# A change to a kernel

A Trainium2 kernel in raw Bass. Each change is traced through the code before it is run; then its result is given, and at the end why.

## The inputs

From the reference program:

~~~python
kernel_name = 'mk_xattn_ffn_d2_seqx_r4_91e8bc'
~~~

The reference program's inputs, by name, type and shape:

~~~text
x: float32 [4, 512, 512]
ctx_1024: float32 [4, 512, 256]
L0_xattn_in_proj_w: float32 [512, 256]
L0_xattn_conv_w: float32 [512, 1, 4]
L0_xattn_conv_b: float32 [512]
L0_xattn_x_proj_w: float32 [48, 512]
L0_xattn_dt_proj_w: float32 [512, 16]
L0_xattn_dt_proj_b: float32 [512]
L0_xattn_A_log: float32 [512, 16]
L0_xattn_D: float32 [512]
L0_ffn_Wr: float32 [512, 32]
L0_ffn_Wg: float32 [32, 512, 352]
L0_ffn_Wu: float32 [32, 512, 352]
L0_ffn_Wd: float32 [32, 352, 512]
L0_ffn_Wsg: float32 [512, 1408]
L0_ffn_Wsu: float32 [512, 1408]
L0_ffn_Wsd: float32 [1408, 512]
L0_ffn_Wse: float32 [512, 1]
L1_xattn_Wq: float32 [512, 512]
L1_xattn_bq: float32 [512]
L1_xattn_Wk: float32 [256, 512]
L1_xattn_bk: float32 [512]
L1_xattn_Wv: float32 [256, 512]
L1_xattn_bv: float32 [512]
L1_xattn_Wkv_dca: float32 [256, 1024]
L1_xattn_bkv_dca: float32 [1024]
L1_xattn_qn_w: float32 [32]
L1_xattn_qn_b: float32 [32]
L1_xattn_kn_w: float32 [32]
L1_xattn_kn_b: float32 [32]
L1_xattn_kn_dca_w: float32 [32]
L1_xattn_kn_dca_b: float32 [32]
L1_xattn_Wo: float32 [512, 512]
L1_xattn_bo: float32 [512]
L1_ffn_router_w: float32 [512, 32]
L1_ffn_router_bias: float32 [32]
L1_ffn_w_gate: float32 [32, 512, 256]
L1_ffn_w_up: float32 [32, 512, 256]
L1_ffn_w_down: float32 [32, 256, 512]
L1_ffn_sw_gate: float32 [512, 512]
L1_ffn_sw_up: float32 [512, 512]
L1_ffn_sw_down: float32 [512, 512]
~~~

## The kernel

This version passes the check below. Parts that the changes do not touch are left out, as marked.

~~~python
from contextlib import ExitStack
import numpy as np
import concourse.bass as bass
from concourse import mybir
F32 = mybir.dt.float32
BF16 = mybir.dt.bfloat16
I32 = mybir.dt.int32
ALU = mybir.AluOpType
ACT = mybir.ActivationFunctionType
AX_X = mybir.AxisListType.X
P = 128
B, S, H = 4, 512, 512
T = B * S
NT = T // P
TB = S // P
KH = H // P
# ... lines 17 to 21 left out
E = 32
# ... lines 23 to 27 left out
HALF = P // 2
# ... lines 29 to 37 left out
GROUPS_HELD = 6
# ... lines 39 to 49 left out
def bc(ap, axis, n):
    u = ap.unsqueeze(axis)
    shape = list(u.shape)
    shape[axis] = n
    return u.to_broadcast(shape)
def hold(eng, sem, value, held):
# ... lines 56 to 63 stand in the diff
        return self.ctx.enter_context(self.nc.psum_tensor(name, shape, F32))
    def sem(self, name):
        self.sems.append(self.nc.alloc_semaphore(name))
        return self.sems[-1]
    def sem0(self, name):
        self.from0.append(self.sem(name))
        return self.from0[-1]
# ... lines 71 to 83 stand in the diff
    c["ones_bf"] = pl.sb("ones_bf", [P, P], BF16)
    c["before_bf"] = pl.sb("before_bf", [P, P], BF16)
    c["slot0"] = pl.sb("slot0", [P, E])
# ... lines 87 to 90 left out
    c["held"] = pl.sem("held")
    with ExitStack() as ctx, nc.Block() as block:
        own = lambda name, shape, dt=F32: ctx.enter_context(nc.sbuf_tensor(name, shape, dt))
# ... lines 94 to 97 left out
        def _(pool):
# ... lines 99 to 103 left out
            pool.iota(idx_i[:, :], [[CAP, E]], base=1, channel_multiplier=0).then_inc(filled, 1)
            pool.iota(tile_i[:, :], [[1, 3]], base=0, channel_multiplier=3).then_inc(filled, 1)
# ... lines 106 to 111 left out
        def _(dve):
# ... lines 113 to 115 left out
            dve.tensor_reduce(c["stack"][:, :], c["ident"][:, :].rearrange("p (q e) -> p e q", e=E), AX_X, ALU.add)\
               .then_inc(cast, 1)
            dve.tensor_copy(c["slot0"][:, :], idx_i[:, :]).then_inc(cast, 1)
# ... lines 119 to 126 stand in the diff
        w_in = pl.sb("w_in", [P, KC, H])
        w_xp = pl.sb("w_xp", [P, KH, XD])
        w_dt = pl.sb("w_dt", [RK, H])
# ... lines 130 to 146 left out
        w1 = pl.sb("w1", [P, TB, S])
        gate = pl.sb("gate", [P, TB, S])
# ... lines 149 to 154 left out
        ve = pl.sb("ve", [P, NT])
        rs = pl.sb("rs", [P, NT])
# ... lines 157 to 160 left out
        sem = {n: pl.sem0("m_" + n) for n in (
            "win", "weights", "xin", "ctxin", "pad", "aexp", "aneg", "diag", "inproj", "xpadc", "conv", "u", "xproj",
            "xdc", "bcout", "bcin0", "bcin1", "bcin2", "bcin3", "dtmm", "abs", "relu", "exp", "onep", "corr", "ln",
            "soft", "dtsum", "dt", "du", "dA", "dBu", "scan", "hc", "dterm", "sum", "stats", "ve", "rs", "nb", "gate", "yz",
            "tr", "xadd", "zfill", "tap", "tapped")}
        bcin = [sem[f"bcin{q}"] for q in range(RING)]
        n_zero = NSLOT0 // P
        flat = "p t s -> p (t s)"
        half = lambda h: slice(h * HB, (h + 1) * HB)
# ... lines 170 to 175 stand in the diff
                def context(b):
                    sp.dma_start(ctxT[:, :, :], I["ctxT"][:, b * S:(b + 1) * S].rearrange("(k p) n -> p k n", p=P))\
                      .then_inc(sem["ctxin"], 16)
# ... lines 179 to 190 left out
                sp.dma_start(w_in[:, :, :], I["in_projT"].rearrange("(k p) n -> p k n", p=P)).then_inc(sem["win"], 16)
# ... lines 192 to 213 left out
            def _(pool):
# ... lines 215 to 223 left out
                pool.wait_ge(sem["ve"], 1)
                pool.tensor_tensor(rs[:, :], ve[:, :], c["minus_half"][:, 0:NT], ALU.pow).then_inc(sem["rs"], 1)
# ... lines 226 to 240 left out
            def _(act):
# ... lines 242 to 262 left out
                def gates(b):
                    act.wait_ge(sem["nb"], 1)
                    act.wait_ge(sem["rs"], 1)
                    if b > 0:
                        act.wait_ge(sem["tr"], TB * b)
                    for t in range(TB):
                        j = b * TB + t
                        act.activation(gate[:, t, :], x[:, j, :], ACT.Silu, scale=rs[:, j:j + 1],
                                       bias=nb[:, j:j + 1]).then_inc(sem["gate"], 1)
# ... lines 272 to 291 left out
                def past_one(b):
                    for t in range(TB):
                        act.wait_ge(sem["exp"], TB * b + t + 1)
                        act.activation(w1[:, t, :], e1[:, t, :], ACT.Identity, bias=one[:, 0:1]).then_inc(sem["onep"], 1)
# ... lines 296 to 299 left out
                def added(b, ts):
                    for t in ts:
                        act.wait_ge(sem["tr"], TB * b + t + 1)
                        act.activation(x[:, b * TB + t, :], ps_w[:, t % 2, :], ACT.Copy).then_inc(sem["xadd"], 1)
# ... lines 304 to 358 left out
            def _(dve):
# ... lines 360 to 385 left out
                        dve.bn_stats(st[:, j, :], x[:, j, :]).then_inc(sem["stats"], 1)
                    dve.wait_ge(sem["stats"], NT)
                    for j in range(NT):
                        dve.bn_aggr(mv[:, j, :], st[:, j, :]).then_inc(sem["stats"], 1)
                    dve.wait_ge(sem["stats"], 2 * NT)
                    dve.tensor_scalar(ve[:, :], mv[:, :, 1], LN_EPS, None, ALU.add).then_inc(sem["ve"], 1)
                def offsets():
                    dve.wait_ge(sem["rs"], 1)
# ... lines 394 to 420 left out
                        dve.wait_ge(sem["gate"], TB * b + t + 1)
                        dve.wait_ge(sem["sum"], 2 * (NST * (b + 1) - 1) + t // HB + 1)
                        dve.tensor_tensor(gate[:, t, :], ps_y[:, t, :], gate[:, t, :], ALU.mult).then_inc(sem["yz"], 1)
                def added(b, ts):
                    for t in ts:
                        dve.wait_ge(sem["tr"], TB * b + t + 1)
                        xt = x[:, b * TB + t, :]
                        dve.tensor_tensor(xt, ps_w[:, t % 2, :], xt, ALU.add).then_inc(sem["xadd"], 1)
# ... lines 429 to 470 left out
            def _(pe):
# ... lines 472 to 478 left out
                            pe.wait_ge(sem["xadd"], TB * (b - 1))
# ... lines 480 to 515 left out
                def turned(b, ls):
                    for lt in ls:
                        pe.wait_ge(sem["yz"], TB * (b + 1))
                        if lt >= 2:
                            pe.wait_ge(sem["xadd"], TB * b + lt - 1)
                        elif b < B - 1:
                            pe.wait_ge(sem["dt"], TB * (b + 2))
                        else:
                            pe.wait_ge(sem["xadd"], TB * b)
# ... lines 525 to 534 left out
                        i.then_inc(sem["tr"], 1)
# ... lines 536 to 553 left out
                pe.wait_ge(sem["win"], 16)
# ... lines 555 to 590 left out
def select(dve, pause, step, ts, vals, m8, k, W, seg, gt, eq, cnt, cum):
    flat = "p t e -> p (t e)"
    at = slice(ts[0], ts[-1] + 1)
    gt, eq, cum, seg, cnt = gt[:, at, :], eq[:, at, :], cum[:, at, :], seg[:, at, :], cnt[:, at]
# ... lines 595 to 599 left out
    step(dve.tensor_tensor(gt, vals, kth, ALU.is_gt), wait=False)
    step(dve.tensor_tensor(eq, vals, kth, ALU.is_equal))
    step(dve.tensor_reduce(cnt, gt, AX_X, ALU.add), wait=False)
    step(dve.tensor_tensor_scan(cum.rearrange(flat), seg.rearrange(flat), eq.rearrange(flat), 0.0, ALU.mult, ALU.add))
# ... lines 604 to 607 left out
def write_slots(pool, D, route, n, reach):
# ... lines 609 to 612 left out
    pool.indirect_dma_start(D["xs1"][:, :], bass.IndirectOffsetOnAxis(route["scat"][:, t, k:k + 1], 0),
                            route["xn"][:, t, 0:H + 2 * K1 + 1], None, bounds_check=NSLOT1 - 1, oob_is_err=False)\
        .then_inc(written[n % LANES1], 16)
def route_stage(nc, c, I, D, x, L, route, ahead=None, out=None):
    K, FS = (K0, FS0) if L == 0 else (K1, FS1)
    FC = FS // P
    NR = E + 1 if L == 0 else E
    R = f"r{L}_"
    slots = D["xs0"] if L == 0 else D["xs1"]
    nslot = NSLOT0 if L == 0 else NSLOT1
# ... lines 623 to 630 stand in the diff
        wu = sb("wu", [P, KH, FS]) if L == 1 else route["wu"]
        wd = sb("wd", [P, FC, H])
        if L == 0:
            xn, xnT = route["xn"], route["xnT"]
        else:
            xn = route["xn"]
            xnT = sb("xnT", [P, B, KH, S])
        h = sb("h", [P, FC, S])
        sg = sb("sg", [P, 2, S])
        if L == 0:
            st = sb("st", [P, TB, 6])
            mv = sb("mv", [P, 2, TB, 2])
            ve = sb("ve", [P, 2, TB])
            rs = sb("rs", [P, 2, TB])
# ... lines 645 to 656 left out
        sel = sb("sel", [P, NT, E])
        hit = sb("hit", [P, TB, K, E])
        cum = hit[:, :, :, :].rearrange("p t k e -> p (t k) e")[:, 0:NT, :]
        pos = sb("pos", [P, NT, E])
# ... lines 661 to 664 left out
        gate = sb("gate", [P, NT])
        tk = sb("tk", [P, TB, K])
        token_i = sb("token_i", [P, NT], I32)
        seg = sb("seg", [P, NT, E])
        seg_t = sb("seg_t", [P, E, NT], BF16)
        few = seg[:, 0:2 * TB, :].rearrange("p (a t) e -> p a t e", a=2)
        if L == 1:
            bias = route["bias"]
            seg8 = sb("seg8", [P, NT, GR])
            sb_ = pos
# ... lines 675 to 692 left out
        lgT = [v[:, :, :].rearrange("p t e -> p (t e)") for v in (pos, sel)] if L == 0 else [sg[:, i, :] for i in range(2)]
        sem = {n: pl.sem(R + n) for n in (
            "win", "winfirst", "wdin", "wrin", "stats", "ve", "rs", "xn", "tr", "xnT", "logits", "lgT", "back", "lg", "centred", "score", "gate",
            "chain", "sel", "pos", "idx", "idx0", "g", "u", "sg", "h", "down", "xadd", "eid", "eidout", "iota", "ones", "seg", "xout", "ahead")}
        LANES = 4
        written = [pl.sem0(R + f"written{lane}") for lane in range(LANES)] if L == 0 else route["written"]
        tiled = "(k p) n -> p k n"
# ... lines 700 to 706 stand in the diff
                if L == 0:
                    sp.dma_start(wr[:, :, :], I["wr0"].rearrange(tiled, p=P)).then_inc(sem["wrin"], 16)
                for which, (f0, f1) in enumerate(parts):
                    for w, name in ((wg, "wsg"), (wu, "wsu")):
                        sp.dma_start(w[:, :, f0:f1], I[f"{name}{L}"][:, f0:f1].rearrange(tiled, p=P)).then_inc(win[which], 16)
                sp.dma_start(wd[:, :, :], I[f"wsd{L}"].rearrange(tiled, p=P)).then_inc(sem["wdin"], 16)
                if L == 0:
                    A, W, loads = route["A"], route["W"], [0]
                    def load(dst, src):
                        sp.dma_start(dst, src).then_inc(sem["ahead"], 16)
                        loads[0] += 1
                    for b in range(B):
                        sp.wait_ge(sem["xadd"], 1 + TB * (b + 1))
                        sp.dma_start(D["x0"][b * S:(b + 1) * S, :].rearrange("(t p) h -> p t h", p=P),
                                     x[:, b * TB:(b + 1) * TB, :]).then_inc(sem["xout"], 16)
                        if b == 0:
# ... lines 723 to 729 left out
                            sp.wait_ge(sem["xout"], 1 + 16)
                            load(A["wkd"], I["wkvd"][:, 0:H].rearrange(tiled, p=P))
                            load(A["wvd"], I["wkvd"][:, H:].rearrange(tiled, p=P))
                        if b == 1:
                            sp.wait_ge(sem["u"], 1 + 2 * FC)
                            load(A["wq"], I["wq"].rearrange(tiled, p=P))
                            sp.wait_ge(sem["xout"], 1 + 32)
# ... lines 737 to 740 left out
                        if b == 2:
# ... lines 742 to 746 left out
                            sp.wait_ge(sem["xout"], 1 + 48)
                            load(A["ctxT"], I["ctxT"][:, 0:S].rearrange(tiled, p=P))
                    sp.wait_ge(sem["xout"], 1 + 16 * B)
                    sp.wait_ge(sem["ahead"], 1 + 16 * loads[0])
                else:
# ... lines 752 to 754 left out
                    sp.wait_ge(sem["eid"], 1 + 1)
                    sp.dma_start(D["expert"].rearrange("(p a) o -> p (a o)", a=3), tei[:, :]).then_inc(sem["eidout"], 16)
                    for e in range(AHEAD):
                        expert_weights(sp, I, ahead, e, e, sem["ahead"])
                    for b in range(B):
                        sp.wait_ge(sem["xadd"], 1 + TB * (b + 1))
                        sp.dma_start(out[b * S:(b + 1) * S, :].rearrange("(t p) h -> p t h", p=P),
                                     x[:, b * TB:(b + 1) * TB, :]).then_inc(route["stored"], 16)
                    sp.wait_ge(sem["eidout"], 1 + 16)
                    sp.wait_ge(sem["ahead"], 1 + 48 * AHEAD)
            @block.gpsimd
            def _(pool):
                pool.memset(seg[:, :, :], 1.0).then_inc(sem["ones"], 1)
                pool.memset(seg_t[:, :, :], 1.0).then_inc(sem["ones"], 1)
                if L == 1:
                    pool.memset(seg8[:, :, :], 1.0).then_inc(sem["ones"], 1)
                pool.wait_ge(sem["ones"], 1 + 2 + L)
                pool.memset(seg[:, :, 0], 0.0).then_inc(sem["seg"], 1)
                pool.memset(seg_t[:, :, 0], 0.0).then_inc(sem["seg"], 1)
                if L == 1:
                    pool.memset(seg8[:, :, 0], 0.0).then_inc(sem["seg"], 1)
                pool.iota(token_i[:, :], [[P, NT]], base=1, channel_multiplier=1).then_inc(sem["iota"], 1)
                for b in range(B if L == 0 else 0):
                    pool.wait_ge(sem["ve"], 1 + b + 1)
                    pool.tensor_tensor(rs[:, b % 2, :], ve[:, b % 2, :], c["minus_half"][:, 0:TB], ALU.pow).then_inc(sem["rs"], 1)
                if L == 0:
                    for t in range(NT):
                        pool.wait_ge(sem["idx"], 1 + t // TB + 1)
# ... lines 783 to 791 left out
                else:
                    for n in range(EARLY):
                        if n < TB * K and n % K == 0:
                            pool.wait_ge(sem["idx0"], 1 + n // K + 1)
                        if n == TB * K:
                            pool.wait_ge(sem["idx"], 1 + B - 1)
                        write_slots(pool, D, route, n, 2)
            @block.scalar
            def _(act):
                def turned(b):
                    for t in range(b * TB, (b + 1) * TB):
                        act.wait_ge(sem["tr"], 1 + t + 1)
                        act.activation(xnT[:, b, :, (t % TB) * P:(t % TB + 1) * P],
                                       ps_t[:, t % 2, :].rearrange("p (k s) -> p k s", s=P), ACT.Copy).then_inc(sem["xnT"], 1)
                def row_logits(b):
                    act.wait_ge(sem["logits"], 1 + b + 1)
                    if b >= 2:
                        act.wait_ge(sem["back"], 1 + b - 1)
                    top = NR if L == 0 else P
                    act.activation(lgT[b % 2][0:top, :], ps_l[b % 2][0:top, :], ACT.Copy).then_inc(sem["lgT"], 1)
                def scores(b):
                    act.wait_ge(sem["back"], 1 + b + 1)
                    back = ps_l[b % 2][:, 0:TB * NR].rearrange("p (t e) -> p t e", e=NR)
                    if L == 0:
                        act.activation(lgs[:, b * TB:(b + 1) * TB, :], back, ACT.Copy).then_inc(sem["lg"], 1)
                    else:
                        act.activation(sc[:, b * TB:(b + 1) * TB, :], back, ACT.Sigmoid).then_inc(sem["lg"], 1)
                def gated(b, f):
# ... lines 820 to 825 left out
                    act.activation(sg[:, f % 2, :], ps_g[:, f % 2, :], ACT.Silu).then_inc(sem["sg"], 1)
# ... lines 827 to 837 left out
                    act.wait_ge(sem["lg"], 1 + B)
                    act.activation(gate[:, :], lgs[:, :, E], ACT.Sigmoid).then_inc(sem["gate"], 1)
                    act.wait_ge(sem["centred"], 1 + 1)
                    act.activation(sc[:, :, :], sc[:, :, :], ACT.Exp).then_inc(sem["score"], 1)
# ... lines 842 to 845 left out
            def _(dve):
                done = [0]
                def step(ins, wait=True):
                    ins.then_inc(sem["chain"], 1)
                    done[0] += 1
                    if wait:
                        dve.wait_ge(sem["chain"], 1 + done[0])
                    return ins
                def pause():
                    dve.sem_inc(c["held"], 1)
# ... lines 856 to 858 left out
                            dve.wait_ge(sem["stats"], 1 + 2 * TB * b)
                        dve.bn_stats(st[:, j, :], x[:, b * TB + j, :]).then_inc(sem["stats"], 1)
                    dve.wait_ge(sem["stats"], 1 + 2 * TB * b + TB)
                    for j in range(TB):
                        if b >= 2:
                            dve.wait_ge(sem["xn"], 1 + TB * (b - 1))
                        dve.bn_aggr(mv[:, b % 2, j, :], st[:, j, :]).then_inc(sem["stats"], 1)
                    dve.wait_ge(sem["stats"], 1 + 2 * TB * (b + 1))
                    if b >= 2:
                        dve.wait_ge(sem["rs"], 1 + b - 1)
                    dve.tensor_scalar(ve[:, b % 2, :], mv[:, b % 2, :, 1], LN_EPS, None, ALU.add).then_inc(sem["ve"], 1)
                def normalised(b):
                    if L == 0:
                        dve.wait_ge(sem["rs"], 1 + b + 1)
# ... lines 873 to 877 left out
                                          ALU.subtract, ALU.mult).then_inc(sem["xn"], 1)
                def product(b, f):
                    n = FC * b + f
                    dve.wait_ge(sem["sg"], 1 + n + 1)
                    dve.wait_ge(sem["u"], 1 + n + 1)
                    if f == 0:
                        dve.wait_ge(sem["down"], 1 + TB * b)
# ... lines 885 to 915 left out
                    dve.tensor_copy(xn[:, bt, H + K:H + 2 * K], ks).then_inc(sem["idx"], 1)
# ... lines 917 to 929 left out
                        dve.tensor_copy(xn[:, t, H + K:H + 2 * K], kt[:, 0:K]).then_inc(sem["idx0"], 1)
# ... lines 931 to 934 left out
                        dve.wait_ge(sem["down"], 1 + TB * b + j + 1)
# ... lines 936 to 938 left out
                                                     in1=xt, op0=ALU.mult, op1=ALU.add).then_inc(sem["xadd"], 1)
                        else:
                            dve.tensor_tensor(xt, ps_t[:, j % 2, :], xt, ALU.add).then_inc(sem["xadd"], 1)
# ... lines 942 to 950 left out
                    dve.wait_ge(sem["lg"], 1 + B)
                dve.wait_ge(sem["seg"], 1 + 2 + L)
                dve.wait_ge(sem["iota"], 1 + 1)
# ... lines 954 to 957 left out
                       .then_inc(sem["centred"], 1)
                    dve.wait_ge(sem["score"], 1 + 1)
# ... lines 960 to 964 left out
                        dve.wait_ge(sem["lg"], 1 + (half[-1] + 1) // TB)
# ... lines 966 to 985 left out
                chosen, so_far = (v[:, :, :].rearrange("p t e -> p (t e)") for v in (cum, eq))
# ... lines 987 to 991 left out
                dve.tensor_tensor(earlier[:, :, :], by_expert(so_far), sel[:, :, :], ALU.subtract).then_inc(sem["sel"], 1)
# ... lines 993 to 1000 left out
                dve.wait_ge(sem["pos"], 1 + 1)
# ... lines 1002 to 1024 left out
                    dve.tensor_copy(tei[:, :], te[:, :]).then_inc(sem["eid"], 1)
                if L == 0:
                    slots_of(0, base1, lambda: product(0, FIRST + 2))
                    dve.wait_ge(sem["gate"], 1 + 1)
# ... lines 1029 to 1046 left out
                else:
# ... lines 1048 to 1060 left out
                    held = tf[0:1, 0:GROUPS_HELD]
# ... lines 1062 to 1070 left out
            def _(pe):
                if L == 0:
                    pe.wait_ge(sem["wrin"], 1 + 16)
                def turn(b):
                    for t in range(b * TB, (b + 1) * TB):
                        pe.wait_ge(sem["xn"], 1 + t + 1)
                        if t >= 2:
                            pe.wait_ge(sem["xnT"], 1 + t - 1)
                        for k in range(KH):
                            i = pe.transpose(ps_t[:, t % 2, k * P:(k + 1) * P], xn[:, t, k * P:(k + 1) * P], c["ident"][:, :])
                        i.then_inc(sem["tr"], 1)
                def logits(b):
                    pe.wait_ge(sem["xnT"], 1 + TB * (b + 1))
                    if b >= 2:
                        pe.wait_ge(sem["lg"], 1 + b - 1)
# ... lines 1086 to 1091 left out
                    i.then_inc(sem["logits"], 1)
                def back(b):
                    pe.wait_ge(sem["lgT"], 1 + b + 1)
# ... lines 1095 to 1101 left out
                    i.then_inc(sem["back"], 1)
# ... lines 1103 to 1110 left out
                def positions():
                    pe.wait_ge(sem["sel"], 1 + 1)
                    pe.wait_ge(sem["lg"], 1 + B)
# ... lines 1114 to 1118 left out
                    i.then_inc(sem["pos"], 1)
                def down(b):
                    pe.wait_ge(sem["h"], 1 + FC * (b + 1))
                    for j in range(TB):
                        pe.wait_ge(sem["xadd"], 1 + (TB * b + j - 1 if j >= 2 else TB * b))
# ... lines 1124 to 1126 left out
                        i.then_inc(sem["down"], 1)
                for b in range(B):
# ... lines 1129 to 1134 left out
                    if b < FIRST:
                        if b == 0:
                            pe.wait_ge(win[0], 1 + 16 * 2)
                        chunk(0, b)
                back(B - 1)
                pe.wait_ge(sem["win"], 1 + 16 * 2)
# ... lines 1141 to 1144 left out
                pe.wait_ge(sem["wdin"], 1 + 16)
                down(0)
                for b in range(1, B):
                    for f in range(FC):
                        chunk(b, f)
                    down(b)
def attention_tiles(pl, xnT, x):
    a = {"xnT": xnT}
    flat = lambda b: xnT[:, b, :, :].rearrange("p k n -> p (k n)")
# ... lines 1154 to 1156 left out
    a["wq"] = xnT[:, 1, :, :]
    a["kd"] = flat(2)[:, 0:B * NG * ND].rearrange("p (b g n) -> p b g n", b=B, g=NG)
    a["dv"] = flat(2)[:, B * NG * ND:2 * B * NG * ND].rearrange("p (a g n) -> p a g n", a=2, g=NG)
    a["kT0"] = xnT[:, 3, :, :]
# ... lines 1161 to 1187 left out
def expert_stage0(nc, c, I, D, x, A, first, xs):
# ... lines 1189 to 1195 left out
    items = {1: [("K", 0)], 2: [("K", 1), ("KT", 0)], 3: [("K", 2), ("KT", 1)], 4: [("K", 3), ("KT", 2)],
             5: [("KD", 0), ("KT", 3)], 6: [("KDT", 0), ("VD", 0)], 7: [("VD", 1)]}
    number = {name: i for i, name in enumerate(n for t in sorted(items) for n in items[t])}
# ... lines 1199 to 1206 stand in the diff
        xsT = pl.sb("e0_xsT", [P, 2, KH, P])
        sg = pl.sb("e0_sg", [P, F0])
        h = pl.sb("e0_h", [P, 2, F0])
        hT = pl.sb("e0_hT", [P, 2, 3, P])
        yo = pl.sb("e0_yo", [P, RING, H])
# ... lines 1212 to 1215 left out
        which = pl.sb("e0_which", [P, 1])
# ... lines 1217 to 1220 left out
        dest = pl.sb("e0_dest", [P, RING, 1], I32)
# ... lines 1222 to 1236 left out
        sem = {n: pl.sem0("e0_" + n) for n in (
            "in0", "in1", "in2", "row0", "row1", "row2", "row3", "hin", "maskin", "tr", "xsT", "g", "u", "sg", "h", "htr", "hT",
            "down", "yo", "out", "preset", "iota", "named", "chosen", "rowed", "dest", "const", "ctxd", "meaned", "centred",
# ... lines 1240 to 1247 left out
        def landed(eng, name):
            eng.wait_ge(full[number[name] % 2], number[name] // 2 + 1)
        def emptied(ins, name):
# ... lines 1251 to 1256 stand in the diff
                def rows(t):
                    sp.dma_start(xs[:, t % XR, :], D["xs0"][t * P:(t + 1) * P, :]).then_inc(row_in[t % XR], 16)
                def fetch(t):
                    q = t % RING
                    if t >= RING:
                        sp.wait_ge(sem["down"], t - RING + 1)
                        sp.wait_ge(sem["dest"], t - RING + 1)
# ... lines 1264 to 1274 left out
            def _(pool):
                pool.iota(slot_i[:, :], [[P, TILES]], base=1, channel_multiplier=1).then_inc(sem["iota"], 1)
                pool.iota(spare_i[:, :], [[1, 1]], base=T + 1, channel_multiplier=1).then_inc(sem["iota"], 1)
# ... lines 1278 to 1283 left out
                pool.affine_select(out=which[:, :], in_=which[:, :], compare_op=ALU.is_ge, fill=0.0, base=-CAP,
                                   pattern=[[0, 1]], channel_multiplier=1).then_inc(sem["iota"], 1)
# ... lines 1286 to 1288 left out
                for i, (m, top, width, span) in enumerate(((mask_r, ND, HD, DCA), (mask_c, P, DCA, HD), (mask_b, P, HD, HD))):
# ... lines 1290 to 1292 left out
                def add(t):
                    pool.wait_ge(sem["yo"], t + 1)
                    if t > 0:
                        pool.wait_ge(sem["out"], 16 * t)
                    pool.indirect_dma_start(D["x0"][:, :], bass.IndirectOffsetOnAxis(dest[:, t % RING, 0:1], 0), yo[:, t % RING, :],
# ... lines 1298 to 1320 left out
            def _(act):
                def gate(t):
# ... lines 1323 to 1325 left out
                    act.activation(sg[:, :], ps_g[:, 0:F0], ACT.Silu).then_inc(sem["sg"], 1)
                def empty(t):
                    act.wait_ge(sem["down"], t + 1)
                    if t >= RING:
                        act.wait_ge(sem["out"], 16 * (t - RING + 1))
                    act.wait_ge(sem["chosen"], t + 1)
                    act.wait_ge(sem["dest"], t + 1)
                    act.activation(yo[:, t % RING, :], ps_o[:, t % 2, :], ACT.Copy, scale=wrow[:, t % RING, :]).then_inc(sem["yo"], 1)
# ... lines 1334 to 1365 left out
            def _(dve):
                def turned_rows(t):
                    dve.wait_ge(sem["tr"], t + 1)
                    if t >= 2:
                        dve.wait_ge(sem["u"], t - 1)
                    dve.tensor_copy(xsT[:, t % 2, :, :], ps_x[:, :].rearrange("p (k s) -> p k s", s=P)).then_inc(sem["xsT"], 1)
                def turned_hidden(t):
                    dve.wait_ge(sem["htr"], t + 1)
                    dve.tensor_copy(hT[:, t % 2, 0:2, :], ps_h[:, 0:2 * P].rearrange("p (c s) -> p c s", s=P))
                    dve.tensor_copy(hT[0:FR, t % 2, 2, :], ps_h[0:FR, 2 * P:3 * P]).then_inc(sem["hT"], 1)
                def product(t):
                    dve.wait_ge(sem["sg"], t + 1)
                    dve.wait_ge(sem["u"], t + 1)
                    dve.tensor_tensor(h[:, t % 2, :], ps_u[:, 0:F0], sg[:, :], ALU.mult).then_inc(sem["h"], 1)
# ... lines 1380 to 1385 left out
                        dve.wait_ge(sem["yo"], t - RING + 1)
# ... lines 1387 to 1392 left out
                    dve.tensor_reduce(wrow[:, q, :], mine[:, t % 2, :], AX_X, ALU.add).then_inc(sem["chosen"], 1)
# ... lines 1394 to 1396 left out
                    dve.tensor_tensor(dest[:, q, :], row_f[:, t % 2, :], which[:, :], ALU.add).then_inc(sem["dest"], 1)
                meant, centred = [0], [0]
# ... lines 1399 to 1401 left out
                        dve.wait_ge(sem["centred"], centred[0])
# ... lines 1403 to 1408 left out
                    dve.tensor_tensor(w, w, bc(m, 2, HD), ALU.subtract).then_inc(sem["centred"], 1)
# ... lines 1410 to 1455 left out
                dve.wait_ge(sem["iota"], 3)
                dve.tensor_copy(slot1[:, :], slot_i[:, :]).then_inc(sem["preset"], 1)
                dve.tensor_copy(spare1[:, :], spare_i[:, :]).then_inc(sem["preset"], 1)
                dve.wait_ge(sem["preset"], 2)
# ... lines 1460 to 1493 left out
            def _(pe):
                half = lambda z: slice(z * CAP, (z + 1) * CAP)
                ident = c["ident"]
                def turn_rows(t):
                    if t >= XR:
                        row_there(pe, t)
                    if t > 0:
                        pe.wait_ge(sem["xsT"], t)
                    for k in range(KH):
                        i = pe.transpose(ps_x[:, k * P:(k + 1) * P], row(t)[:, k:H:KH], ident[:, :])
                    i.then_inc(sem["tr"], 1)
                def up(t):
                    pe.wait_ge(sem["xsT"], t + 1)
# ... lines 1507 to 1509 left out
                    for ps, w, name in ((ps_g, "wg", "g"), (ps_u, "wu", "u")):
                        if t > 0:
                            pe.wait_ge(sem["sg"] if name == "g" else sem["h"], t)
# ... lines 1513 to 1518 left out
                def turn_hidden(t):
                    pe.wait_ge(sem["h"], t + 1)
                    if t > 0:
                        pe.wait_ge(sem["hT"], t)
                    for f, m in chunks:
                        i = pe.transpose(ps_h[0:m, f * P:(f + 1) * P], h[:, t % 2, f * P:f * P + m], ident[:, :])
                    i.then_inc(sem["htr"], 1)
                def down(t):
                    pe.wait_ge(sem["hT"], t + 1)
                    if t >= 2:
                        pe.wait_ge(sem["yo"], t - 1)
# ... lines 1530 to 1533 left out
                    i.then_inc(sem["down"], 1)
# ... lines 1535 to 1548 left out
                def key(j):
                    pe.wait_ge(sem["centred"], 2)
# ... lines 1551 to 1561 left out
                def dca_key():
                    pe.wait_ge(sem["centred"], 4)
# ... lines 1564 to 1568 left out
                for t in range(TILES):
# ... lines 1570 to 1584 left out
                    down(t)
def expert_weights(sp, I, W, e, s, sem):
    for a, name in ((0, "wg1"), (1, "wu1")):
        sp.dma_start(W["wgu"][:, s, :, a * F1:(a + 1) * F1], I[name][bass.ds(e, 1), :, :]
                     .rearrange("o (p k) f -> p (o k) f", k=KH)).then_inc(sem, 16)
    sp.dma_start(W["wd"][:, s, :, :], I["wd1"][bass.ds(e, 1), :, :]
# ... lines 1591 to 1598 stand in the diff
        PER = OUT // (2 * RING)
        ends, written, stored = route["ends"], route["written"], route["stored"]
        pl.adopt(written + [stored])
# ... lines 1602 to 1611 left out
        xsT = pl.sb("e1_xsT", [P, 2, KH, P])
        sg = pl.sb("e1_sg", [P, 2, F1])
        h = pl.sb("e1_h", [P, 2, F1])
        hT = pl.sb("e1_hT", [P, 2, NW, P])
        yo = pl.sb("e1_yo", [P, OUT, H])
        cgu = pl.sb("e1_cgu", [P, 2, KH, 2 * F1])
        cd = pl.sb("e1_cd", [P, 2, NW, H])
        ids = pl.sb("e1_ids", [1, 2 * NTILE1], I32)
# ... lines 1620 to 1623 left out
        apart = pl.sb("e1_apart", [1, 2 * NTILE1], I32)
        after_i = pl.sb("e1_afteri", [1, 2 * NTILE1], I32)
        after = pl.sb("e1_after", [1, 2 * NTILE1], I32)
# ... lines 1627 to 1632 left out
        dest = pl.sb("e1_dest", [HALF, OUT, 2], I32)
# ... lines 1634 to 1636 left out
        sem = {n: pl.sem("e1_" + n) for n in ("ids", "w0", "w1", "w2", "w3", "ready", "xsT", "gu", "sg", "h",
                                              "htr", "hT", "down", "yo", "added", "preset", "iota", "named", "chosen", "dest",
                                              "apart", "after", "cgu", "cd")}
# ... lines 1640 to 1644 left out
        ROUNDS = -(-NTILE1 // RING)
        LAST = NTILE1 - (ROUNDS - 1) * RING
        assert 1 < LAST <= RING
# ... lines 1648 to 1654 stand in the diff
                sp.dma_start(ids[0:1, :], D["expert"][0:2 * NTILE1, :].rearrange("n o -> o n")).then_inc(sem["ids"], 16)
                def announce(s, turn):
                    hold(sp, landed[s], 1 + 48 * (turn + (1 if s >= AHEAD else 0)), c["held"])
                    sp.sem_inc(sem["ready"], 1)
                def refill(e, q):
                    last = sp.value_load(ends[0:1, bass.ds(e, 1)], min_val=0, max_val=NTILE1)
                    hold(sp, sem["down"], 1 + last, c["held"])
# ... lines 1662 to 1673 left out
            def _(pool):
                pool.iota(slot_i[:, :], [[P, NTILE1]], base=1, channel_multiplier=1).then_inc(sem["iota"], 1)
                pool.iota(spare_i[:, :], [[HALF, 4]], base=T + 1, channel_multiplier=1).then_inc(sem["iota"], 1)
                pool.iota(after_i[:, :], [[32, NTILE1 // 2], [32, 2], [0, 2]], base=-32, channel_multiplier=0).then_inc(sem["iota"], 1)
                pool.iota(within_i[:, :], [[32, NTILE1 // 2], [0, 2]], base=0, channel_multiplier=0).then_inc(sem["iota"], 1)
# ... lines 1679 to 1683 left out
                pool.wait_ge(sem["after"], 1 + 2)
                def scatter(q, s):
                    pool.indirect_dma_start(out[:, :], bass.IndirectOffsetOnAxis(dest[:, q, s:s + 1], 0), yo[half(s), q, :], None,
                                            bounds_check=T + 2 * P - 1, oob_is_err=True, compute_op=ALU.add)\
                        .then_inc(out_of[q % 2], 16)
                def add(t, q, turn):
                    own, other = out_of[q % 2], out_of[1 - q % 2]
                    early = isinstance(turn, int) and turn == 0 and q < 3
                    own_before = 16 * OUT * turn + 32 * (q // 2)
                    others_before = 16 * OUT * turn + 32 * ((q + 1) // 2)
                    hold(pool, sem["yo"], 1 + t + 1, c["held"])
                    if early:
                        if q > 1:
                            hold(pool, own, own_before, c["held"])
                        if q > 0:
                            hold(pool, other, others_before, c["held"])
                    else:
                        apart_first = pool.value_load(after[0:1, bass.ds(2 * t, 1)], min_val=32, max_val=16 * NTILE1)
                        hold(pool, own, own_before, c["held"])
                        hold(pool, other, apart_first, c["held"])
                    if not (isinstance(turn, int) and turn == 0 and q < 2):
                        pool.sem_inc(sem["added"], 1)
                    scatter(q, 0)
                    if early:
                        hold(pool, own, own_before + 16, c["held"])
# ... lines 1709 to 1724 left out
            def _(act):
                def gate(t, q):
                    act.wait_ge(sem["gu"], 1 + t + 1)
                    act.wait_ge(sem["h"], 1 + t)
                    act.activation(sg[:, q % 2, :], ps_g[:, q % 2, 0:F1], ACT.Silu).then_inc(sem["sg"], 1)
                def empty(t, q, first=False):
                    act.wait_ge(sem["down"], 1 + t + 1)
                    if not first:
                        act.wait_ge(sem["added"], 1 + t - OUT + 1)
                    act.wait_ge(sem["dest"], 1 + t + 1)
                    act.activation(yo[:, q % OUT, :], ps_o[:, q % 2, :], ACT.Copy, scale=wrow[:, q % OUT, :])\
                       .then_inc(sem["yo"], 1)
# ... lines 1737 to 1746 left out
                def copied(t, q):
                    e = act.value_load(ids[0:1, bass.ds(2 * t + 1, 1)], min_val=0, max_val=E - 1)
                    hold(act, sem["ready"], 1 + e + 1, c["held"])
                    act.activation(cgu[:, q % 2, :, :], wgu[:, bass.ds(e % RING, 1), :, :].rearrange("p o k n -> p (o k) n"),
                                   ACT.Copy).then_inc(sem["cgu"], 1)
# ... lines 1752 to 1756 left out
                def reload(t, q):
# ... lines 1758 to 1760 left out
                    if place == RING - 2 and not (known and group + 2 >= GROUPS):
                        hold(act, sem["xsT"], 1 + t + 2, c["held"])
# ... lines 1763 to 1769 left out
                    if place == 1 and not (known and group + 1 >= GROUPS):
                        hold(act, sem["dest"], 1 + t - 1, c["held"])
# ... lines 1772 to 1775 left out
                act.wait_ge(sem["ids"], 1 + 16)
# ... lines 1777 to 1812 left out
            def _(dve):
# ... lines 1814 to 1817 left out
                        dve.wait_ge(sem["gu"], 1 + t - 1)
                    part = slice(q % RING * NQ, (q % RING + 1) * NQ)
                    dve.transpose(xsT[:, q % 2, :, :].rearrange("p k (s j) -> p k s j", j=DQ),
                                  xs[:, q // RING % 2, part, :].rearrange("p s (i k) -> p k s i", k=KH)).then_inc(sem["xsT"], 1)
                def turned_hidden(t, q):
                    dve.wait_ge(sem["htr"], 1 + t + 1)
                    dve.tensor_copy(hT[:, q % 2, :, :], ps_h[:, q % 2, 0:NW * P].rearrange("p (c s) -> p c s", s=P))\
                       .then_inc(sem["hT"], 1)
                def product(t, q):
                    dve.wait_ge(sem["sg"], 1 + t + 1)
# ... lines 1828 to 1830 left out
                    hold(dve, sem["ready"], 1 + e + 1, c["held"])
                    if not (isinstance(t, int) and t < 2):
                        dve.wait_ge(sem["down"], 1 + t - 1)
                    dve.tensor_copy(cd[:, q % 2, :, :], wd[:, bass.ds(e % RING, 1), :, :].rearrange("p o k n -> p (o k) n"))\
                       .then_inc(sem["cd"], 1)
                def addressed(t, q, n):
# ... lines 1837 to 1841 left out
                        dve.wait_ge(sem["yo"], 1 + t - OUT + 1)
                        dve.wait_ge(sem["added"], 1 + t - OUT + 1)
# ... lines 1844 to 1849 left out
                    dve.tensor_reduce(wrow[:, q, :], mine[:, q % 2, :], AX_X, ALU.add).then_inc(sem["chosen"], 1)
                    dve.scalar_tensor_tensor(out=dest[:, q, :], in0=pad[:, q % 2, :], scalar=-1.0, in1=word,
                                             op0=ALU.add, op1=ALU.add).then_inc(sem["dest"], 1)
# ... lines 1853 to 1863 left out
                dve.wait_ge(sem["iota"], 1 + 4)
                dve.tensor_copy(slot1[:, :], slot_i[:, :]).then_inc(sem["preset"], 1)
                dve.tensor_copy(spare1[:, :], spare_i[:, :]).then_inc(sem["preset"], 1)
                dve.wait_ge(sem["ids"], 1 + 16)
                dve.tensor_tensor(apart[:, 1:], ids[:, 1:], ids[:, 0:2 * NTILE1 - 1], ALU.not_equal).then_inc(sem["apart"], 1)
                dve.wait_ge(sem["apart"], 1 + 1)
                dve.scalar_tensor_tensor(out=after[:, 1:], in0=apart[:, 1:], scalar=32.0, in1=after_i[:, 1:],
                                         op0=ALU.mult, op1=ALU.add).then_inc(sem["after"], 1)
                dve.scalar_tensor_tensor(out=within[:, :], in0=apart[:, 1::2], scalar=16.0, in1=within_i[:, :],
                                         op0=ALU.mult, op1=ALU.add).then_inc(sem["after"], 1)
                dve.wait_ge(sem["preset"], 1 + 2)
# ... lines 1875 to 1882 left out
            def _(pe):
                def expert_of(t):
                    e = pe.value_load(ids[0:1, bass.ds(2 * t, 1)], min_val=0, max_val=E - 1)
                    hold(pe, sem["ready"], 1 + e + 1, c["held"])
                    return e
                def up(t, q, e):
                    pe.wait_ge(sem["xsT"], 1 + t + 1)
                    pe.wait_ge(sem["cgu"], 1 + t + 1)
# ... lines 1891 to 1895 left out
                    j.then_inc(sem["gu"], 1)
                def turn_hidden(t, q):
# ... lines 1898 to 1903 left out
                    j.then_inc(sem["htr"], 1)
                def down(t, q, first=False):
                    e = pe.value_load(ids[0:1, bass.ds(2 * t, 1)], min_val=0, max_val=E - 1)
                    pe.wait_ge(sem["hT"], 1 + t + 1)
                    pe.wait_ge(sem["cd"], 1 + t + 1)
                    if not first:
                        pe.wait_ge(sem["yo"], 1 + t - 1)
# ... lines 1911 to 1915 left out
                    j.then_inc(sem["down"], 1)
                def a_round(i, first=False, last=False):
                    for q in range(LAST if last else RING):
# ... lines 1919 to 1923 left out
                        if not (first and q == 0):
                            down(t - 1, q + RING - 1, first and q == 1)
                pe.wait_ge(sem["ids"], 1 + 16)
# ... lines 1927 to 1931 left out
                down(NTILE1 - 1, LAST - 1)
def attention_stage(nc, c, I, D, x, A, ln1, wr1, bias1):
# ... lines 1934 to 1964 left out
    number = {name: i for i, name in enumerate(order)}
    head_order = [n for n in order if n[0] in ("K", "Q")]
    head_no = {name: i for i, name in enumerate(head_order)}
# ... lines 1968 to 1971 left out
        if i + LEAD < NU:
            pairs += [(1, i + LEAD, z) for z in range(2)]
    pair_no = {name: r for r, name in enumerate(pairs)}
# ... lines 1975 to 1982 stand in the diff
        wo = sb("wo", [P, KH, H])
        bo = sb("bo", [P, H])
# ... lines 1985 to 1989 left out
        xn = sb("xn", [P, 2, H])
        xnT = sb("xnT", [P, 2, KH, P])
        st = sb("st", [P, TB, 6])
        mv = sb("mv", [P, 2, TB, 2])
        ve = sb("ve", [P, TB])
        rs = sb("rs", [P, 2, TB])
# ... lines 1996 to 2013 left out
        sem = {n: pl.sem0("a_" + n) for n in (
            "win", "wvin", "ctx0", "ctx1", "summed", "meaned", "vefirst", "rsfirst",
            "stats", "ve", "rs", "xn", "full0", "full1", "free0", "free1", "cent", "sq", "var", "root", "rstd", "hn",
# ... lines 2017 to 2026 left out
        def landed(eng, name):
            eng.wait_ge(full[number[name] % 2], number[name] // 2 + 1)
        def emptied(ins, name):
            ins.then_inc(free[number[name] % 2], 1)
        def taken(eng, name):
# ... lines 2032 to 2037 stand in the diff
                def context(b):
                    sp.dma_start(ctxT[:, b % 2, :, :], I["ctxT"][:, b * S:(b + 1) * S].rearrange("(k p) n -> p k n", p=P))\
# ... lines 2040 to 2052 left out
                sp.dma_start(bv2[:, :, :], I["bvcols"].rearrange("p (a g) -> p a g", a=2)).then_inc(sem["win"], 16)
                sp.dma_start(wo[:, :, :], I["wo"].rearrange(tiled, p=P)).then_inc(sem["win"], 16)
                sp.dma_start(bo[:, :], I["bo"].to_broadcast([P, H])).then_inc(sem["win"], 16)
# ... lines 2056 to 2070 left out
            def _(pool):
                def token_scale(b):
                    if b == 0:
                        for h in range(2):
                            two = slice(2 * h, 2 * h + 2)
                            pool.wait_ge(sem["vefirst"], h + 1)
                            pool.tensor_tensor(rs[:, 0, two], ve[:, two], c["minus_half"][:, 0:2], ALU.pow).then_inc(sem["rsfirst"], 1)
                        return
                    pool.wait_ge(sem["ve"], b)
                    pool.tensor_tensor(rs[:, b % 2, :], ve[:, :], c["minus_half"][:, 0:TB], ALU.pow).then_inc(sem["rs"], 1)
# ... lines 2081 to 2089 left out
                def biased(b):
                    pool.wait_ge(sem["win"], 16 * 3)
                    pool.wait_ge(sem["xn"], TB * (b + 1))
# ... lines 2093 to 2572 left out
            def _(pe):
# ... lines 2574 to 2833 left out
                weigh(B - 1, 3)
                weigh_d(B - 1, 3)
                for j in range(TB):
# ... lines 2837 to 2849 stand in the diff
        scat0 = pl.sb("scat0", [P, NT, K0], I32)
        ln1 = pl.sb("ln1", [P, NT, 3])
# ... lines 2852 to 2862 stand in the diff
                xs0 = wide[:, NT * XW:NT * XW + ROWS0 * XW].rearrange("p (t w) -> p t w", t=ROWS0)
                route0 = {"scat": scat0, "xnT": xnT0, "A": A, "W": first, "xs": xs0,
                          "wg": wide[:, 0:KH * FS0].rearrange("p (k n) -> p k n", k=KH),
                          "wu": wide[:, KH * FS0:].rearrange("p (k n) -> p k n", k=KH),
                          "xn": tile0[:, :].rearrange("p (t w) -> p t w", t=NT)}
# ... lines 2868 to 2873 left out
        if upto >= 5:
            route1 = {"ln": ln1, "wr": wr1, "bias": bias1, "scat": pl.sb("scat1", [P, NT, K1], I32), "ends": pl.sb("ends", [1, 1 + E], I32),
                      "xn": pl.sb("r1_xn", [P, NT, H + 2 * K1 + 2]), "rows_held": pl.sb("rows_held", [1, GROUPS_HELD], I32),
                      "written": [pl.sem(f"r1_written{lane}") for lane in range(LANES1)], "stored": pl.sem("r1_stored")}
            W = {"wgu": pl.sb("e1_wgu", [P, RING1, KH, 2 * F1]), "wd": pl.sb("e1_wd", [P, RING1, F1 // P, H])}
# ... lines 2879 to 2884 stand in the diff
            @block.sync
            def _(sp):
                sp.dma_start(out[0:T, :].rearrange("(t p) h -> p t h", p=P), x[:, :, :]).then_inc(stored, 16)
# ... lines 2888 to 2924 left out
~~~

## The check

Each version is built for the chip and then run in the instruction-level simulator with its race detector on. The run must end, and the outputs must be finite and agree with the reference within bounds. A version can fail by a data race, a semaphore race, a deadlock, NaN or inf, wrong values, a read of memory that it has not written, or a refusal by the build. The simulator fills memory that was never written with NaN and refuses most reads of bytes that still belong to an earlier tile.

## Change 1, to the kernel above

~~~diff
--- before.py
+++ after.py
@@ -56,8 +56,8 @@
     eng.wait_ge(sem, value)
     eng.sem_inc(held, 1)
 class Pools:
-    def __init__(self, nc, ctx):
-        self.nc, self.ctx, self.sems, self.from0 = nc, ctx, [], []
+    def __init__(self, nc, ctx, c):
+        self.nc, self.ctx, self.c, self.sems, self.from0 = nc, ctx, c, [], []
     def sb(self, name, shape, dt=F32):
         return self.ctx.enter_context(self.nc.sbuf_tensor(name, shape, dt))
     def ps(self, name, shape):
@@ -71,13 +71,16 @@
     def adopt(self, sems):
         self.sems.extend(sems)
         self.from0.extend(sems)
-    def start_at_one(self):
-        for i, s in enumerate(s for s in self.sems if s not in self.from0):
-            (self.nc.gpsimd, self.nc.vector, self.nc.scalar, self.nc.sync)[i % 4].sem_inc(s, 1)
-        self.nc.all_engine_barrier()
-    def clear(self):
-        self.nc.clear_and_free_semaphores(self.sems)
-        self.nc.all_engine_barrier()
+    def start_at_one(self, makers):
+        for eng, sems in makers:
+            for s in sems:
+                eng.sem_inc(s, 1)
+    def leave(self):
+        self.c["left"].extend(self.sems)
+    def begin(self):
+        if self.c["left"]:
+            self.nc.clear_and_free_semaphores(list(self.c["left"]))
+            self.c["left"].clear()
 def constants(nc, pl, c):
     c["ident"] = pl.sb("ident", [P, P])
     c["zeros"] = pl.sb("zeros", [P, P])
@@ -119,8 +122,8 @@
             dve.tensor_copy(c["tile_no"][:, :], tile_i[:, :]).then_inc(cast, 1)
 def mamba_stage(nc, pl0, c, I, D, x):
     with ExitStack() as ctx:
-        pl = Pools(nc, ctx)
-        ctx.callback(pl.clear)
+        pl = Pools(nc, ctx, c)
+        ctx.callback(pl.leave)
         RING = 4
         HB = TB // 2
         N_IT = B * NST
@@ -170,6 +173,7 @@
         FILLS = (T + P) // P + 1 + n_zero
         def convolved(b, t):
             return t + 1 if b == 0 else TB * b - HB + t + 1
+        pl.begin()
         with nc.Block() as block:
             @block.sync
             def _(sp):
@@ -623,8 +627,8 @@
     scat = route["scat"]
     XU = H + 2 * K + 1
     with ExitStack() as ctx:
-        pl = Pools(nc, ctx)
-        ctx.callback(pl.clear)
+        pl = Pools(nc, ctx, c)
+        ctx.callback(pl.leave)
         sb = lambda n, shape, dt=F32: pl.sb(R + n, shape, dt)
         wr = sb("wr", [P, KH, NR]) if L == 0 else route["wr"]
         wg = sb("wg", [P, KH, FS]) if L == 1 else route["wg"]
@@ -700,7 +704,11 @@
         FIRST = 3 if L == 0 else 0
         parts = ((0, FIRST * P), (FIRST * P, FS)) if L == 0 else ((0, FS),)
         win = (sem["winfirst"], sem["win"]) if L == 0 else (sem["win"],)
-        pl.start_at_one()
+        pl.begin()
+        pl.start_at_one([(eng, [sem[n] for n in names.split()]) for eng, names in (
+            (nc.sync, "win winfirst wdin wrin xout eidout ahead"), (nc.tensor, "tr logits back pos g u down"),
+            (nc.scalar, "xnT lgT lg sg gate score"), (nc.gpsimd, "ones seg iota rs"),
+            (nc.vector, "stats ve xn chain centred sel eid idx idx0 h xadd"))])
         with nc.Block() as block:
             @block.sync
             def _(sp):
@@ -1199,8 +1207,8 @@
     heads = [("K", 0), ("K", 1), ("K", 2), ("K", 3), ("KD", 0)]
     head_no = {name: i for i, name in enumerate(heads)}
     with ExitStack() as ctx:
-        pl = Pools(nc, ctx)
-        ctx.callback(pl.clear)
+        pl = Pools(nc, ctx, c)
+        ctx.callback(pl.leave)
         W = first + [tile_views(pl.sb("e0_w2", [P, NT * XW]))]
         row = lambda t: A["row0"] if t == 0 else xs[:, t % XR, :]
         row_there = lambda eng, t: eng.wait_ge(row_in[t % XR], 16 * (t // XR))
@@ -1251,6 +1259,7 @@
             ins.then_inc(free[number[name] % 2], 1)
         def taken(eng, name):
             eng.wait_ge(free[number[name] % 2], number[name] // 2 + 1)
+        pl.begin()
         with nc.Block() as block:
             @block.sync
             def _(sp):
@@ -1591,8 +1600,8 @@
                  .rearrange("o (p c) n -> p (o c) n", c=F1 // P)).then_inc(sem, 16)
 def expert_stage1(nc, c, I, D, x, route, W, out):
     with ExitStack() as ctx:
-        pl = Pools(nc, ctx)
-        ctx.callback(pl.clear)
+        pl = Pools(nc, ctx, c)
+        ctx.callback(pl.leave)
         NW = F1 // P
         RING = RING1
         OUT = 4 * RING
@@ -1648,7 +1657,10 @@
         TURNS = -(-NTILE1 // OUT)
         REST = NTILE1 - (TURNS - 1) * OUT
         assert 1 < REST <= OUT and NTILE1 % RING == 0 and OUT % 2 == 0
-        pl.start_at_one()
+        pl.begin()
+        pl.start_at_one([(eng, [sem[n] for n in names.split()]) for eng, names in (
+            (nc.sync, "ids w0 w1 w2 w3 ready"), (nc.tensor, "gu htr down"), (nc.scalar, "sg yo cgu"), (nc.gpsimd, "added iota"),
+            (nc.vector, "xsT h hT preset named chosen dest apart after cd"))])
         with nc.Block() as block:
             @block.sync
             def _(sp):
@@ -1975,8 +1987,8 @@
     def keys_in(a):
         return P if a < TB - 1 else KT
     with ExitStack() as ctx:
-        pl = Pools(nc, ctx)
-        ctx.callback(pl.clear)
+        pl = Pools(nc, ctx, c)
+        ctx.callback(pl.leave)
         sb = lambda n, shape, dt=F32: pl.sb("a_" + n, shape, dt)
         HR = 3
         wv = sb("wv", [P, KC, H])
@@ -2032,6 +2044,7 @@
             eng.wait_ge(free[number[name] % 2], number[name] // 2 + 1)
         def pair_bank(which, i, z):
             return 2 * (pair_no[which, i, z] % 3)
+        pl.begin()
         with nc.Block() as block:
             @block.sync
             def _(sp):
@@ -2837,13 +2850,13 @@
                     out_project(B - 1, j)
 def program(nc, I, out, upto=9):
     with ExitStack() as ctx:
-        pl = Pools(nc, ctx)
+        c = {"left": []}
+        pl = Pools(nc, ctx, c)
         D = {"bc": nc.dram_tensor("bc_rows", (B * 2 * NST, S), F32).ap(),
              "xs0": nc.dram_tensor("slots_in0", (NSLOT0, XW), F32).ap(),
              "xs1": nc.dram_tensor("slots_in1", (NSLOT1, XW), F32).ap(),
              "x0": nc.dram_tensor("x_after0", (2 * (T + P), H), F32).ap(),
              "expert": nc.dram_tensor("tile_expert", (3 * P, 1), I32).ap()}
-        c = {}
         x = pl.sb("x_resid", [P, NT, H])
         constants(nc, pl, c)
         mamba_stage(nc, pl, c, I, D, x)
@@ -2852,11 +2865,11 @@
         wr1 = pl.sb("wr1", [P, KH, E])
         bias1 = pl.sb("bias1", [P, E])
         with ExitStack() as held:
-            shared = Pools(nc, held)
+            shared = Pools(nc, held, c)
             xnT0 = shared.sb("r0_xnT", [P, B, KH, S])
             A = attention_tiles(shared, xnT0, x)
             with ExitStack() as early:
-                held0 = Pools(nc, early)
+                held0 = Pools(nc, early, c)
                 tile0 = held0.sb("e0_w0", [P, NT * XW])
                 wide = held0.sb("r0_wgu", [P, 2 * KH * FS0])
                 first = [tile_views(tile0), tile_views(wide[:, 0:NT * XW])]
@@ -2879,6 +2892,8 @@
             route_stage(nc, c, I, D, x, 1, route1, W, out)
         if upto >= 6:
             expert_stage1(nc, c, I, D, x, route1, W, out)
+            pl.begin()
+            nc.all_engine_barrier()
             return
         stored = pl.sem("stored")
         with nc.Block() as block:
~~~

### Trace

1. Diff in order.
 - `Pools.__init__` takes `c` and stores it.
 - `start_at_one(makers)` emits `sem_inc(s, 1)` per engine list and drops its `all_engine_barrier`.
 - `clear` becomes `leave`, which appends `self.sems` to `c["left"]`. `begin` clears and frees that list, with no barrier.
 - Mamba, expert 0 and attention: new constructor, callback `leave`, `pl.begin()` before the Block.
 - Route: `begin`, then an increment table over 35 names.
 - Expert 1: the same over 24 names, with `begin` first.
 - `program`: `c = {"left": []}` is made earlier, `shared` and `held0` get `c`, and the end of the `upto >= 6` branch gets `pl.begin()` and a barrier.
 - No SBUF, PSUM or DRAM shape moves.

2. Is `c` complete wherever it is used? `c = {"left": []}` now precedes `Pools(nc, ctx, c)`, and the later `c = {}` is deleted. `constants(nc, pl, c)` only adds keys in its printed lines. Every stage has `c` as a parameter: `mamba_stage(nc, pl0, c, ...)`, `route_stage(nc, c, ...)`, `expert_stage0(nc, c, ...)`, `expert_stage1(nc, c, ...)`, `attention_stage(nc, c, ...)`. `shared` and `held0` never call `leave`, so they add nothing to the list.

3. Does the route table cover every semaphore in the route dictionary?
 - Sync has win, winfirst, wdin, wrin, xout, eidout, ahead (7).
 - Tensor has tr, logits, back, pos, g, u, down (7).
 - Scalar has xnT, lgT, lg, sg, gate, score (6).
 - Gpsimd has ones, seg, iota, rs (4).
 - Vector has stats, ve, xn, chain, centred, sel, eid, idx, idx0, h, xadd (11).
 - The sum is 35. The dictionary has ten names through `xnT`, twenty through `pos`, thirty through `eidout`, and then iota, ones, seg, xout, ahead: 35. Every name appears once.
 - `written` comes from `sem0` at L=0 and from `route["written"]` at L=1, so it was never raised to one here.

4. The same for expert 1. Sync has 6 (ids, w0 to w3, ready), tensor 3 (gu, htr, down), scalar 3 (sg, yo, cgu), gpsimd 2 (added, iota), vector 10 (xsT, h, hT, preset, named, chosen, dest, apart, after, cd). That is 24, against ten names through `h`, twenty through `dest`, and apart, after, cgu, cd. `written` and `stored` enter through `adopt`, which also puts them in `from0`. `out_of` is waited on as `own_before`, without a leading 1. Lines 1640 to 1644 are left out. A further `pl.sem` there that is waited on from one would be stuck, but no printed line shows one.

5. With the barrier gone, can a consumer meet its wait early, or never? Take `tr`. The tensor queue executes `sem_inc(tr, 1)` before its first transpose, and each `i.then_inc(sem["tr"], 1)` fires on completion. The Scalar wait `1 + t + 1` is 2 at t=0, so both the initial increment and tile 0 are needed. At t=7 it is 9, and at t=15 it is 17. Waits that ask only for the initial value, such as `dve.wait_ge(sem["down"], 1 + TB * b)` at b=0, need value 1, which the tensor queue gives before its body. No engine waits ahead of its own initial increments, so no cycle is made.

6. Is each listed engine really the one that increments? The printed lines agree.
 - `rs`, `ones`, `seg` and `iota` are on Pool.
 - `xnT`, `lgT`, `lg`, `sg`, `gate` and `score` are on Scalar.
 - `stats`, `ve`, `xn`, `centred`, `sel`, `eid`, `idx`, `idx0`, `xadd` and `chain` are on Vector.
 - `tr`, `logits`, `back`, `pos` and `down` are on tensor.
 - In expert 1, `ready` is `sp.sem_inc`, `added` is `pool.sem_inc`, `yo` and `cgu` are on Scalar, and `cd`, `dest` and `after` are on Vector.
 - The increments of `g`, `u` and route `h` lie in omitted lines. Even another incrementer there would leave totals intact.

7. DMA counters: `sp.sem_inc(win, 1)` is executed before `sp.dma_start(...).then_inc(win[which], 16)` is issued. The wait `1 + 16 * 2` = 33 needs both full transfers plus the one. The Trainium skill's DMA page says that only the full count means the data landed; 33 is the full count. `xout` waits 17, 33, 49 and 65 at its four points, each with exactly that many increments issued.

8. Is `sem_inc` legal on the tensor queue, which the old rotation did not use? `hold(pe, sem["ready"], ...)` already runs `eng.sem_inc(held, 1)` with `eng` as the tensor engine. Legal.

9. Can a clear strike a semaphore still being waited on? The left list holds the previous stage's semaphores, and its Block has exited. Does the Block exit join the engines? Mamba follows `constants` with no clear or barrier between them even before the change. No printed mamba wait names `filled` or `cast`, so the Block likely supplies the join. Before the change the clear also stood directly after a Block exit. The clear therefore follows the old stage's last wait.

10. Does a clear race with the new stage's initial increments? Route 0 allocates its 39 semaphores while mamba's 47 are still held, so the numbers are disjoint. `begin` then clears only mamba's, and an engine that runs ahead touches only route 0's. Expert 0 may reuse mamba's numbers. Their clear was issued before route 0's Block, and that Block's exit separates it from their next use. Middle trip: attention's numbers are freed at route 1's `begin` and may be used by expert 1, with route 1's Block exit between. Every `start_at_one` follows all printed `pl.sem` calls of its stage.

11. Allocations between stages: `r1_written` and `r1_stored` are taken in `program` before route 1. They can only get numbers freed at an earlier stage's `begin`, whose Block has ended. Expert 1 adopts them, so they enter the list once and are cleared after that Block.

12. Are there enough semaphores? The Trainium skill gives 256 per core. Mamba plus route 0 is 47 + 39 = 86; route 1 plus expert 1 is 35 + 24 plus a few. Expert 0 beside attention is the widest pair, with its lists partly left out. The total cannot be formed; the printed parts suggest well below 256, minus whatever is reserved.

13. Last trip: expert 1's exit runs `leave`, then `pl.begin()` on the program's pool clears the shared list, and `nc.all_engine_barrier()` follows. The first trip finds `c["left"]` empty in mamba and skips the clear.

14. Weighing: the riskiest new access is the unbarriered clear beside the initial increments of the next stage. Allocation before `pl.begin()` closes it, since the numbers are disjoint, and the following Block's exit covers reuse. What remains is the omitted semaphore lists and the peak count. The forecast is a pass.

Verdict before the run: it passes the check (chance of passing: 82 in 100).

### Result

The version passed the check.

## Why change 1 passed

A near version failed with a semaphore race:

~~~text
SemaphoreRace: Activation (I-12084) waits for semaphore $117 r1_tr >= 2, which can be met by Pool (I-11706) (incremented it to 1), PE (I-12649) (incremented it to 2) and also by PE (I-12649) (incremented it to 2), PE (I-12654) (incremented it to 3): on hardware the wait may pass after either.
~~~

From that version to this one:

~~~diff
--- before.py
+++ after.py
@@ -72,7 +72,8 @@
         self.sems.extend(sems)
         self.from0.extend(sems)
-    def start_at_one(self):
-        for i, s in enumerate(s for s in self.sems if s not in self.from0):
-            (self.nc.gpsimd, self.nc.tensor)[i % 2].sem_inc(s, 1)
+    def start_at_one(self, makers):
+        for eng, sems in makers:
+            for s in sems:
+                eng.sem_inc(s, 1)
     def leave(self):
         self.c["left"].extend(self.sems)
@@ -705,5 +706,8 @@
         win = (sem["winfirst"], sem["win"]) if L == 0 else (sem["win"],)
         pl.begin()
-        pl.start_at_one()
+        pl.start_at_one([(eng, [sem[n] for n in names.split()]) for eng, names in (
+            (nc.sync, "win winfirst wdin wrin xout eidout ahead"), (nc.tensor, "tr logits back pos g u down"),
+            (nc.scalar, "xnT lgT lg sg gate score"), (nc.gpsimd, "ones seg iota rs"),
+            (nc.vector, "stats ve xn chain centred sel eid idx idx0 h xadd"))])
         with nc.Block() as block:
             @block.sync
@@ -1655,5 +1659,7 @@
         assert 1 < REST <= OUT and NTILE1 % RING == 0 and OUT % 2 == 0
         pl.begin()
-        pl.start_at_one()
+        pl.start_at_one([(eng, [sem[n] for n in names.split()]) for eng, names in (
+            (nc.sync, "ids w0 w1 w2 w3 ready"), (nc.tensor, "gu htr down"), (nc.scalar, "sg yo cgu"), (nc.gpsimd, "added iota"),
+            (nc.vector, "xsT h hT preset named chosen dest apart after cd"))])
         with nc.Block() as block:
             @block.sync
~~~

The place most easily broken is the initial increment once `all_engine_barrier` has gone from `start_at_one`. In the near version it went round `(self.nc.gpsimd, self.nc.tensor)[i % 2]`. `r1_tr` is the ninth name, index 8, so Pool raised it, while `i.then_inc(sem["tr"], 1)` is on PE.

Nothing ordered the two engines. The message says so: Activation's wait for `r1_tr` >= 2 can be met by Pool's increment and PE's first, or by PE's first and second (I-12649, I-12654). The rule is the message's: a threshold that different sets of increments can meet is refused.

This version puts `tr` under `nc.tensor`, so the initial increment precedes the transposes in one queue. 2 is then always reached by the first `i.then_inc`. The other names follow their visible incrementers in the same way, for instance `xnT` under `nc.scalar` and `ready` under `nc.sync`. In the original kernel the barrier after the increments protected them all.

Early data in the near version is unlikely on a chip: Pool adds at most 1, so 2 still implies the first PE increment. Not run.

The trace in hindsight. The forecast was right. Step 6 decides it, by matching engines to names, but gives the wrong reason. Its "Even another incrementer there would leave totals intact" dismisses the danger: the near version has intact totals and is refused, since Pool's 1 and PE's increments are unordered.

The counts recount: 35, 24, 39 and 47 hold. Step 5 shows that 2 needs the initial increment and tile 0, which is true here because both come from PE. Step 14 ranks the clear as the riskiest place and omits ownership.

Steps 4, 6 and 12 rest partly on left-out lines, and steps 9 to 11 on an inferred join at Block exit. The pass settles for the checker that omitted incrementers, semaphore count and clears raise no complaint.

To carry over. When a barrier after initial semaphore increments is removed, check that each such increment is ordered before the later increments of that semaphore, for instance by being issued ahead of them in the queue of the engine that makes them. Correct totals alone do not satisfy the race check.
